# A change to a kernel

A Trainium2 kernel in raw Bass. Each change is traced through the code before it is run; then its result is given, and at the end why.

## The inputs

From the reference program:

~~~python
kernel_name = 'mk_gnn_preln_d2_gnn_r32_376f50'
~~~

The reference program's inputs, by name, type and shape:

~~~text
x: float32 [50000, 128]
src: int32 [25000]
dst: int32 [25000]
edge_attr_64: float32 [25000, 64]
L0_gnn_W_embed: float32 [128, 128]
L0_gnn_a_src: float32 [4, 32]
L0_gnn_a_dst: float32 [4, 32]
L0_gnn_W_lin: float32 [128, 128]
L0_gnn_bias: float32 [128]
L1_gnn_W1: float32 [320, 128]
L1_gnn_b1: float32 [128]
L1_gnn_W2: float32 [128, 128]
L1_gnn_b2: float32 [128]
L1_gnn_Wa: float32 [64, 1]
L1_gnn_ba: float32 [1]
~~~

## The kernel

This version passes the check below. Parts that the changes do not touch are left out, as marked.

~~~python
from contextlib import ExitStack
import concourse.bass as bass
from concourse import mybir
F32 = mybir.dt.float32
BF16 = mybir.dt.bfloat16
I32 = mybir.dt.int32
U8 = mybir.dt.uint8
ALU = mybir.AluOpType
ACT = mybir.ActivationFunctionType
AX_X = mybir.AxisListType.X
P = 128
D = 128
# ... lines 13 to 15 left out
ROWS = 8
NODES_PER_IT = P * ROWS
# ... lines 18 to 20 left out
def gnn_program(nc, x, src, dst, bond, w_embed, a_src, a_dst, w_lin, bias0, w1, b1, w2, b2, wa, ba, out):
    N = x.shape[0]
    E = src.shape[0]
    BOND = bond.shape[1]
    COLS = -(-E // P)
    COLS += -COLS % COLS_PER_IT
    ITS = COLS // COLS_PER_IT
    FULL = E // COLS
    TAIL = E - FULL * COLS
    LAST = FULL
    assert FULL == P - 1 and 0 < TAIL < COLS and ITS % 2 == 1
    assert ITS == -(-N // NODES_PER_IT) and (NODES_PER_IT * ITS - N) % ROWS == 0
    PAD = N + P - 1
    def node0(it):
        return N - NODES_PER_IT if isinstance(it, int) and it == ITS - 1 else NODES_PER_IT * it
    def past(k):
        return not isinstance(k, int) or k > 0
    ROWS_OUT = N + 4 * P
    W = 2 * D
    halves = out.rearrange("n (s d) -> (n s) d", s=2)
    bonds2 = nc.dram_tensor("bond_rows", (2 * P * COLS, BOND), F32, kind="Internal").ap()
    bonds = bonds2[0:P * COLS, :]
# ... lines 43 to 49 stand in the diff
            return ctx.enter_context(nc.sbuf_tensor(name, shape, dt))
        def sem(name):
            return ctx.enter_context(nc.semaphore(name))
        ps = [ctx.enter_context(nc.psum_tensor(f"bank{i}", [P, 512], F32)) for i in range(8)]
        G4 = COLS_PER_IT
        HW = D + HEADS
        H = sb("H", [P, COLS * HW])
        H3 = H[:, :].rearrange("p (j w) -> p j w", w=HW)
        Z = H3[:, :, D:HW]
        BD = sb("BD", [P, COLS * BOND])
        XE = sb("XE", [P, 2, COLS_PER_IT, 2, D])
        XN = sb("XN", [P, 2, ROWS, D])
        R = sb("R", [P, 16, D])
        TS = sb("TS", [P, 2, 512])
        O = sb("O", [P, 2, ROWS, D])
        BS = sb("BS", [P, 2, COLS_PER_IT, D])
        key0i = BD[:, 0:COLS].bitcast(I32)
        key1i = BD[:, COLS:2 * COLS].bitcast(I32)
# ... lines 68 to 74 left out
        Rw = R[:, :, :].rearrange("p t d -> p (t d)")
# ... lines 76 to 91 left out
        ones = BD[:, 12032:12032 + P]
# ... lines 93 to 97 left out
        w2s = BD[:, 12288:12288 + D]
        abr = BD[:, 11776:11776 + 2 * D].rearrange("p (k d) -> p k d", k=2)
        zeros = BD[:, 11520:11520 + 2 * D]
        wabr = BD[:, 12416:12416 + BOND]
        babr = sb("babr", [P, 1])
        b1c = sb("b1c", [P, 1])
        brow, rest = (BD[0:3, 8704 + n * 2 * D:8704 + (n + 1) * 2 * D].rearrange("p (n d) -> p n d", n=2) for n in range(2))
        high, mid = (BD[0:3, 9216 + n * D:9216 + (n + 1) * D].bitcast(BF16).rearrange("p (n d) -> p n d", n=2) for n in range(2))
        b3 = sb("b3", [3, 2, 512], BF16)
        on3 = sb("on3", [3, P], BF16)
        LN = 24
        st = sb("st", [P, 4, LN // 2, 6])
        std = sb("std", [P, 4, LN])
        rstd = sb("rstd", [P, 4, LN])
        nmr = sb("nmr", [P, 4, LN])
# ... lines 113 to 115 left out
        count = BD[:, 512:512 + (2 * NCH + 1) * COLS].rearrange("p (n j) -> p n j", j=COLS)
        hit = BD[:, 2304:2304 + CH * COLS]
        lane = BD[:, 10240:10240 + COLS]
        left = BD[:, 10496:10496 + COLS]
        rank = BD[:, 10752:10752 + COLS].bitcast(I32)
        pairs = BD[:, 11008:11008 + 2 * COLS].bitcast(I32).rearrange("p (j s) -> p j s", s=2)
        falls = BD[:, 9760:9760 + COLS]
        rank1 = sb("rank1", [P, 1], I32)
        pair1 = sb("pair1", [P, 2], I32)
        unsorted = sb("unsorted", [P, 1], I32)
        down = sb("down", [P, 1])
        Nf = XN[:, :, :, :].rearrange("p u r d -> p (u r d)")
        Xf = XE[:, :, :, :, :].rearrange("p u c s d -> p (u c s d)")
        Of = O[:, :, :, :].rearrange("p u r d -> p (u r d)")
        Bf = BS[:, :, :, :].rearrange("p u c d -> p (u c d)")
        hend, emask, rsrc, bond1 = *(Bf[:, n * COLS:(n + 1) * COLS] for n in range(3)), Bf[:, 920:920 + BOND]
        sidx = Bf[:, 3 * COLS:4 * COLS].bitcast(I32)
        breaks = Bf[:, 4 * COLS:5 * COLS + 1]
        pen, penn = breaks[:, 0:COLS], breaks[:, 1:COLS + 1]
        def col(j):
# ... lines 136 to 142 stand in the diff
        def edge(it, g):
            return G4 * (it - AHEAD) + g
        def edge_gathers(pool, it, landed, first=False):
            for c in range(G4):
# ... lines 147 to 158 stand in the diff
            eng.dma_start(idx0[:, s, :], bass.AP(tensor=keys.tensor, offset=0, ap=[[COLS, P], [1, G4]])).then_inc(ld_first, 16)
        ix_known, ix_again, ld_again = sem("ix_known"), sem("ix_again"), sem("ld_again")
        pads_set, tri_init, consts, zeroed, wchain = (sem(n) for n in (
            "pads_set", "tri_init", "consts", "zeroed", "wchain"))
        (checked, summed, order_known, ld_all, ranks_ready, rank_copied, rank_go, ranked_out, ld_ranked, lanes_set, counted) = (
            sem(n) for n in ("checked", "summed", "order_known", "ld_all", "ranks_ready", "rank_copied", "rank_go", "ranked_out",
                             "ld_ranked", "lanes_set", "counted"))
        dummy_rows, b_parts = sem("dummy_rows"), sem("b_parts")
        bond_tail, bond_rows, bond_zero, ld_unranked = (sem(n) for n in ("bond_tail", "bond_rows", "bond_zero", "ld_unranked"))
        def setup_sync(sp):
            load_first(sp, 0, src)
            sp.wait_ge(pads_set, 3)
            for t, a in ((key0i, dst), (key1i, src)):
                sp.dma_start(t[0:SPLIT, :], a[0:SPLIT * COLS].rearrange("(p j) -> p j", j=COLS)).then_inc(ld_idx, 16)
                sp.dma_start(t[SPLIT:FULL, :], a[SPLIT * COLS:FULL * COLS].rearrange("(p j) -> p j", j=COLS)).then_inc(ld_idx, 16)
# ... lines 174 to 182 left out
            with sp.If(flag > 0):
                sp.dma_start(H[:, 0:E].bitcast(I32), dst.rearrange("(o e) -> o e", o=1).to_broadcast([P, E])).then_inc(ld_all, 16)
# ... lines 185 to 193 left out
        def setup_scalar(act):
# ... lines 195 to 201 left out
            act.dma_start(brow[:, 0, :], bias0.rearrange("(o c) -> o c", o=1).to_broadcast([3, D])).then_inc(ld_bias, 16)
            act.dma_start(brow[:, 1, :], b2.rearrange("(o c) -> o c", o=1).to_broadcast([3, D])).then_inc(ld_bias, 16)
            act.dma_start(wes[:, 0:D], w_embed).then_inc(ld_w, 16)
            act.dma_start(wls[:, 0:D], w_lin).then_inc(ld_w, 16)
            act.dma_start(abr[:, 0, :], a_src.rearrange("(o h) d -> o (h d)", o=1).to_broadcast([P, D])).then_inc(ld_w, 16)
            act.dma_start(abr[:, 1, :], a_dst.rearrange("(o h) d -> o (h d)", o=1).to_broadcast([P, D])).then_inc(ld_w, 16)
# ... lines 208 to 211 left out
            act.dma_start(wabr[:, :], wa.rearrange("c o -> o c").to_broadcast([P, BOND])).then_inc(ld_w, 16)
            act.dma_start(babr[:, :], ba.rearrange("(o c) -> o c", o=1).to_broadcast([P, 1])).then_inc(ld_w, 16)
            with nc.allow_non_contiguous_dma(reason="a bias per partition"):
                act.dma_start(b1c[:, :], b1.rearrange("(p o) -> p o", o=1)).then_inc(ld_w, 16)
        def setup_gpsimd(pool):
# ... lines 217 to 231 left out
            with pool.If(pool.value_load(unsorted[0:1, 0:1]) > 0):
# ... lines 233 to 236 left out
                with pool.Fori(0, COLS) as j:
                    nc.gpsimd.tensor_copy(rank1[:, :], rank[:, bass.ds(j, 1)]).then_inc(rank_copied, 1)
                    nc.gpsimd.tensor_copy(pair1[:, :], pairs[:, bass.ds(j, 1), :].rearrange("p o s -> p (o s)")).then_inc(rank_copied, 1)
                    nc.gpsimd.tensor_copy(bond1[:, :], H[:, bass.ds(j * BOND, BOND)]).then_inc(rank_copied, 1)
                    pool.wait_ge(rank_copied, 3 * j + 3)
                    pool.sem_inc(rank_go, 1)
                    pool.indirect_dma_start(ranked, bass.IndirectOffsetOnAxis(rank1[:, 0:1], 0), pair1[:, :], None,
                                            bounds_check=lim, oob_is_err=True).then_inc(ranked_out, 16)
                    pool.indirect_dma_start(bonds, bass.IndirectOffsetOnAxis(rank1[:, 0:1], 0), bond1[:, :], None,
# ... lines 246 to 256 left out
        def setup_vector(dve):
# ... lines 258 to 269 left out
            nc.vector.memset(st[:, :, :, :], 0.0)
# ... lines 271 to 284 left out
            link(nc.vector.tensor_tensor(rest, brow, high, ALU.subtract))
            link(nc.vector.tensor_copy(mid, rest))
            nc.vector.tensor_scalar(brow, high, ident[0:3, 0:1], None, ALU.mult)
            link(nc.vector.tensor_tensor(rest, rest, mid, ALU.subtract))
            link(nc.vector.scalar_tensor_tensor(brow, mid, ident[0:3, 1:2], brow, ALU.mult, ALU.add))
            for layer in range(2):
                c = 3 + layer
                nc.vector.scalar_tensor_tensor(b3[:, layer, 0:c * D].rearrange("p (c d) -> p c d", d=D),
                                               rest[:, layer, :].unsqueeze(1).to_broadcast([3, c, D]), ident[0:3, 2:3],
                                               brow[:, layer, :].unsqueeze(1).to_broadcast([3, c, D]), ALU.mult, ALU.add
# ... lines 295 to 298 left out
            with dve.If(dve.value_load(unsorted[0:1, 0:1]) > 0):
# ... lines 300 to 311 left out
                with dve.Fori(0, COLS) as j:
                    k = key0[:, bass.ds(j, 1)]
# ... lines 314 to 319 left out
                    for c in range(NCH):
                        keys = H[:, c * CH * COLS:(c + 1) * CH * COLS]
                        before = ltri[:, P + c * CH:P + (c + 1) * CH].rearrange("p (q o) -> p q o", o=1).to_broadcast([P, CH, COLS])
                        chain_j(nc.vector.scalar_tensor_tensor(hit, keys, k, ltri[:, 0:1].to_broadcast([P, CH * COLS]),
                                                               ALU.is_lt, ALU.mult, accum_out=count[:, c, bass.ds(j, 1)]))
                        chain_j(nc.vector.scalar_tensor_tensor(hit3, keys.rearrange("p (q j) -> p q j", j=COLS), k, before,
                                                               ALU.is_equal, ALU.mult, accum_out=count[:, NCH + c, bass.ds(j, 1)]))
                    chain_j(nc.vector.tensor_scalar(left, lane, lane[:, bass.ds(j, 1)], None, ALU.is_lt))
                    chain_j(nc.vector.scalar_tensor_tensor(hit[:, 0:COLS], key0[:, :], k, left, ALU.is_equal, ALU.mult,
                                                           accum_out=count[:, 2 * NCH, bass.ds(j, 1)]))
# ... lines 330 to 346 left out
        stc = st[:, 0, :, :]
        st3 = st[:, :, :, :].rearrange("p u t (s m) -> p u (t s) m", s=2)
        sa, var = (Nf[:, n * 16:(n + 1) * 16].rearrange("p (u t) -> p u t", u=2) for n in range(2))
        sm, sc = Nf[:, 32:40], Nf[:, 40:48]
        def mean_of(slot):
            return st3[:, slot, :, 1]
        def spread_of(slot):
            return st3[:, slot, :, 2]
        def stats(tile_ap, t):
            return nc.vector.bn_stats(stc[:, t, :], tile_ap)
        def moments(link, par, lo, hi, done):
            link(nc.vector.tensor_tensor(sm[:, lo:hi], stc[:, lo:hi, 1], stc[:, lo:hi, 4], ALU.subtract))
            nc.vector.tensor_tensor(sa[:, par, lo:hi], stc[:, lo:hi, 1], stc[:, lo:hi, 4], ALU.add)
            nc.vector.tensor_tensor(sc[:, lo:hi], stc[:, lo:hi, 2], stc[:, lo:hi, 5], ALU.add)
            link(nc.vector.tensor_tensor(sm[:, lo:hi], sm[:, lo:hi], sm[:, lo:hi], ALU.mult))
            nc.vector.scalar_tensor_tensor(var[:, par, lo:hi], sm[:, lo:hi], D / 4.0, sc[:, lo:hi], ALU.mult, ALU.add).then_inc(done, 1)
        def scales(link, par, lo, hi, done):
            link(nc.vector.reciprocal(rstd[:, par, lo:hi], std[:, par, lo:hi]))
            nc.vector.scalar_tensor_tensor(nmr[:, par, lo:hi], sa[:, par, lo:hi], -0.5, rstd[:, par, lo:hi],
                                           ALU.mult, ALU.mult).then_inc(done, 1)
        def root(par, lo, hi, done):
            nc.scalar.activation(std[:, par, lo:hi], var[:, par, lo:hi], ACT.Sqrt, bias=epsc[:, 0:1], scale=1.0 / D).then_inc(done, 1)
        def upto(it, last):
# ... lines 370 to 382 stand in the diff
            "l0_var", "l0_std", "l0_norm", "l0_edge_rows", "l0_node_rows"))
        t_ready, ts_ready, mm_done, h_taken, out_taken = (sem(n) for n in (
            "l0_transposed", "l0_ts", "l0_products", "l0_h_taken", "l0_out_taken"))
        h1_ready, rows_done = sem("l0_h1"), sem("l0_rows")
        prepared, vchain = sem("l0_prepared"), sem("l0_vchain")
        psT, psA, psB = ps[0:2], ps[2:4], ps[4:8]
        def every4(eng, body):
            for it in range(ITS):
                body(it, it % 4, it // 4)
        def nodes(it):
            return 0 <= it < ITS
        def edges(it):
            return AHEAD <= it < STOP
        def ahead(it):
            return it < ITS
        def rows_turn(it):
            return ITS + (1, 2, 4)[it - ITS]
        def late_turn(it):
            return ITS + (3, 5, 6)[it - ITS]
        def edge_turns(it):
            return it // 4 + (it % 4 >= AHEAD)
        def rows_stored(eng, *slots):
            for u in slots:
                for half in range(2):
# ... lines 407 to 413 stand in the diff
        def rows_sync(sp, flag):
# ... lines 415 to 424 stand in the diff
                if nodes(it - 3):
                    store(it - 3, 1)
                if nodes(it - 2):
                    store(it - 2, 0)
# ... lines 429 to 436 stand in the diff
                    n = E // PIECES
                    sp.dma_start(bonds2[bass.ds(flag * (P * COLS) + it * n, n), :].rearrange("e c -> (e c)").rearrange("(a m) -> a m", a=P),
                                 bond[it * n:(it + 1) * n, :].rearrange("e c -> (e c)").rearrange("(a m) -> a m", a=P)
# ... lines 440 to 448 stand in the diff
            def link(ins):
                links[0] += 1
                ins.then_inc(prepared, 1)
                dve.wait_ge(prepared, links[0])
            def measure(it, lo, hi):
                u, last = it % 4, None
                for pair in range(lo, hi):
                    g = pair // 2
                    if not (edges(it) if pair % 2 else nodes(it)):
                        continue
                    if pair == 0:
                        dve.wait_ge(ld_xn[u], 16 * (it // 4 + 1))
# ... lines 461 to 478 stand in the diff
                nc.vector.reciprocal(rstd[:, u, lo:hi], std[:, u, lo:hi]).then_inc(vchain, 1)
                dve.wait_ge(vchain, turn)
                nc.vector.scalar_tensor_tensor(nmr[:, u, lo:hi], mean_of(u)[:, lo:hi], -1.0, rstd[:, u, lo:hi],
                                               ALU.mult, ALU.mult).then_inc(norm_ready, 1)
            def source_scales(it):
                nc.vector.tensor_copy(rsrc[:, edge(it, 0):edge(it, G4)], rstd[:, it % 4, SRC:16:4])
            def take(it, g):
# ... lines 486 to 505 stand in the diff
                nc.vector.tensor_scalar(hmask[:, :], key0[:, :], key0[:, 0:1], None, ALU.is_equal)
                link(nc.vector.tensor_tensor(same[:, 1:COLS], key0[:, 1:COLS], key0[:, 0:COLS - 1], ALU.is_equal))
                nc.vector.tensor_scalar(e[:, 0:COLS - 1], nsame[:, 0:COLS - 1], -1.0, 1.0, ALU.mult, ALU.add)
                link(nc.vector.tensor_scalar(e[:, COLS - 1:COLS], key0[:, COLS - 1:COLS], nextf[:, 0:1], None, ALU.not_equal))
                link(nc.vector.tensor_tensor(hends, e, hmask[:, :], ALU.mult))
            def scatter_rows():
                nc.vector.tensor_reduce(hashead[:, :], hends, AX_X, ALU.add)
                link(nc.vector.tensor_tensor(emask[:, :], e, hends, ALU.subtract))
                nc.vector.tensor_scalar(nextf[:, :], hashead[:, :], -far, far, ALU.mult, ALU.add)
                link(nc.vector.tensor_scalar(off, emask[:, :], -far, far, ALU.mult, ALU.add))
                nc.vector.tensor_tensor(sidx[:, :], off, key0[:, :], ALU.add)
                link(nc.vector.tensor_tensor(hidx[:, :], nextf[:, :], key0[:, 0:1], ALU.add))
                nc.vector.tensor_scalar(key1[:, :], key1[:, :], 2.0, 1.0, ALU.mult, ALU.add)
            def logit_weights():
                dve.wait_ge(ld_w, 16 * 11)
                for k, res in ((0, wes[:, D:D + HEADS]), (1, wls[:, D:D + HEADS])):
                    prod = BD[:, 10752 + k * D:10752 + (k + 1) * D]
# ... lines 523 to 529 left out
            rs4 = rsrc.unsqueeze(2).to_broadcast([P, COLS, HEADS])
# ... lines 531 to 563 left out
            def body(it):
                if it:
                    take(it - 1, G4 - 1)
                if edges(it):
# ... lines 568 to 572 left out
                if edges(it + 1) and not ahead(it + 1):
                    measure(it + 1, 4, 8).then_inc(var_ready, 1)
                if ahead(it + 1):
                    scales((it + 1) % 4, 0, LN if nodes(it - 2) else 16, it + 2)
                    if edges(it + 1):
# ... lines 578 to 591 left out
                if edges(it + 1):
# ... lines 593 to 604 left out
                if edges(it + 1):
# ... lines 606 to 623 left out
                if edges(it + 1):
# ... lines 625 to 629 left out
                if edges(it + 2) and not ahead(it + 2):
# ... lines 631 to 652 left out
            for n in range(2):
                hs = slice(2 * n, 2 * n + 2)
                nc.vector.tensor_tensor(Z[:, :, hs], Z[:, :, hs], run[:, :, hs], ALU.subtract).then_inc(s_shift, 1)
# ... lines 656 to 660 left out
            link(last)
            for h in range(HEADS):
                last = nc.vector.tensor_tensor_scan(run[:, ::-1, h], nsame[:, ::-1], run[:, ::-1, h], 0.0, ALU.mult, ALU.max)
            link(last)
        def rows_scalar(act):
            def take_h(it, g):
                act.wait_ge(mm_done, G4 * it + g + 1)
                nc.scalar.copy(H3[:, edge(it, g):edge(it, g) + 1, :], psA[g % 2][:, 0:HW].unsqueeze(1)).then_inc(h_taken, 1)
            def root(u, lo, hi, turn):
                act.wait_ge(var_ready, turn)
                nc.scalar.activation(std[:, u, lo:hi], spread_of(u)[:, lo:hi], ACT.Sqrt, bias=epsc[:, 0:1],
                                     scale=1.0 / D).then_inc(std_ready, 1)
            def scale_nodes(it, g):
                u = it % 4
                if g % 2 == 0 and nodes(it - 4):
# ... lines 676 to 690 stand in the diff
            def body(it):
                for g in range(G4):
                    act.wait_ge(t_ready, G4 * it + g + 1)
                    if G4 * it + g >= 2:
                        act.wait_ge(mm_done, G4 * it + g - 1)
                    lo, hi = 0 if nodes(it) else 2 * D, 4 * D if edges(it) else 2 * D
                    nc.scalar.activation(TS[:, g % 2, lo:hi], psT[g % 2][:, lo:hi], ACT.Relu).then_inc(ts_ready, 1)
                    if g == 0 and edges(it - 1):
                        take_h(it - 1, G4 - 1)
                    if g and edges(it):
                        take_h(it, g - 1)
                    if g < 2 and nodes(it):
                        scale_nodes(it, g + 2)
                    if g >= 2 and nodes(it + 1):
                        scale_nodes(it + 1, g - 2)
# ... lines 706 to 713 left out
                    if g == 1 and edges(it + 1) and not ahead(it + 1):
# ... lines 715 to 724 left out
                    act.wait_ge(dummy_rows, 16 * 4)
                    act.wait_ge(bond_tail, 16)
                body(it)
            take_h(STOP - 1, G4 - 1)
            nc.scalar.activation(std[:, 0, 0:1], epsc[:, :], ACT.Exp)
            for n in range(2):
                hs = slice(2 * n, 2 * n + 2)
                act.wait_ge(s_shift, n + 1)
                nc.scalar.activation(Z[:, :, hs], Z[:, :, hs], ACT.Exp).then_inc(s_exp, 1)
        def rows_tensor(pe):
            def flip(it, g):
                u = it % 4
                if edges(it):
                    pe.wait_ge(re_ready, edge(it, g) + 1)
                if nodes(it):
# ... lines 740 to 746 stand in the diff
            def product(it, g):
                a, b, t = psA[g % 2], psB[g], TS[:, g % 2, :]
                if it:
                    pe.wait_ge(out_taken, G4 * it + g - 3)
                if edges(it) and edge(it, g) >= 2:
                    pe.wait_ge(h_taken, edge(it, g) - 1)
                lo, hi = 0 if nodes(it) else 2 * D, 3 * D + HEADS if edges(it) else 2 * D
                nc.tensor.matmul(b[:, lo:hi], on3[:, :], b3[:, 0, lo:hi], start=True, stop=False, skip_group_check=True)
                pe.wait_ge(ts_ready, G4 * it + g + 1)
                if edges(it):
                    nc.tensor.matmul(a[:, 0:D + HEADS], t[:, SRC * D:(SRC + 1) * D], wes[:, :], start=True, stop=True, skip_group_check=True)
                if nodes(it):
                    for r in range(2):
                        last = nc.tensor.matmul(b[:, r * D:(r + 1) * D], t[:, r * D:(r + 1) * D], wls[:, 0:D],
                                                start=False, stop=r == 1 and not edges(it), skip_group_check=True)
                if edges(it):
                    last = nc.tensor.matmul(b[:, 2 * D:3 * D + HEADS], t[:, DST * D:(DST + 1) * D], wls[:, :],
# ... lines 764 to 775 left out
        RO4 = [BD[:, a:a + 1024].rearrange("p (c w) -> p c w", w=W) for a in (3072, 0, 1024, 2048)]
        HR, TAILROW = BD[:, 8192:8448], BD[:, 8448:8576]
        DG = [BD[:, 8704 + u * 512:9216 + u * 512].rearrange("p (c q) -> p c q", q=P) for u in range(4)]
        TW, JOIN = BD[:, 10752:10752 + HW], BD[:, 10884:10884 + D]
        rec = BD[:, 11012:11076].rearrange("p (n c h) -> p n c h", n=4, h=HEADS)
        small = BD[:, 11076:11108].rearrange("p (n h) -> p n h", h=HEADS)
        tot, drop = small[:, 0:2, :], small[:, 2:4, :]
        w_head, w_tail, denom = small[:, 4, :], TW[:, D:HW], small[:, 5, :]
        m_h, m_t = (Nf[:, 512 + n * 256:768 + n * 256] for n in range(2))
        p_h, p_t = (Nf[:, 1024 + n * 256:1280 + n * 256] for n in range(2))
        carry_mask, tail_mask = Nf[:, 1536:1664], Nf[:, 1664:1792]
        work = Xf.rearrange("p (s h q) -> p s h q", s=2, q=256)
        sc_done = [sem(f"sc_done{u}") for u in range(4)]
        st_h = [sem(f"sc_kept{u}") for u in range(4)]
        (sc_x1, sc_var, sc_std, sc_norm, sc_h1, sc_rows, sc_chain, sc_carry, sc_heads, sc_tail, sc_tailrow) = (
            sem("sc_" + n) for n in ("x1", "var", "std", "norm", "h1", "rows", "chain", "carry", "heads",
                                     "tail", "tail_row"))
        sc_diag, sc_dgo, sc_picked, sc_keys, sc_ends, sc_drop, sc_weights, sc_masks, sc_tailw = (sem("sc_" + n) for n in (
            "diagonals", "diag_go", "picked", "keys", "ends", "drop", "weights", "masks", "tail_weighed"))
# ... lines 795 to 801 stand in the diff
        def load_bonds(sp, it, u):
            sp.dma_start(BC4[u], bonds.rearrange("(p j) c -> p (j c)", j=COLS)[:, bass.ds(blk(it) * (G4 * BOND), G4 * BOND)]
                         ).then_inc(ld_c[u], 16)
        def sums_sync(sp):
            def body(it, u, k):
                sp.wait_ge(sc_h1, it + 1)
                sp.wait_ge(sc_picked, it + 1)
                sp.sem_inc(sc_lgo, 1)
                if upto(it, ITS - 2):
                    sp.wait_ge(sc_x1, it + 2)
                else:
                    sp.wait_ge(sc_tailw, 1)
                sp.dma_start(H3[:, bass.ds(it * G4, G4), 0:D], RO4[u][:, :, 0:D]).then_inc(st_h[u], 16)
                if upto(it, ITS - 5):
                    load_base(sp, it + 4, u)
# ... lines 817 to 826 left out
        def sums_vector(dve):
# ... lines 828 to 832 left out
            def body(it, u, k):
# ... lines 834 to 839 left out
                at = bass.ds(it * G4, G4)
                hv = H3[:, at, 0:D]
                pv = Z[:, at, :].unsqueeze(3).to_broadcast([P, G4, HEADS, HD])
                h3 = hv.rearrange("p c (h d) -> p c h d", d=HD)
                after = bass.ds(it * G4 + G4, G4)
                def step(c):
                    j = it * G4 + c
                    left_of = col(j if isinstance(it, int) and j == 0 else j - 1)
                    mark(nc.vector.scalar_tensor_tensor(H[:, col(j)], H[:, left_of], same[:, bass.ds(j, 1)], H[:, col(j)],
# ... lines 849 to 851 left out
                if before:
                    dve.wait_ge(sc_std, it)
                    mark(nc.vector.reciprocal(rstd[:, prev, 0:G4], std[:, prev, 0:G4]))
                else:
                    mark(nc.vector.memset(rstd[:, prev, 0:G4], 0.0))
                need(2)
                step(0)
                if before:
                    mark(nc.vector.tensor_tensor(rstd[:, prev, 0:G4], rstd[:, prev, 0:G4], emask[:, bass.ds(it * G4 - G4, G4)],
                                                 ALU.mult))
                else:
                    mark(nc.vector.memset(nmr[:, prev, 0:G4], 0.0))
# ... lines 864 to 869 left out
                if before:
                    nc.vector.scalar_tensor_tensor(nmr[:, prev, 0:G4], mean_of(prev)[:, 0:G4], -1.0, rstd[:, prev, 0:G4],
                                                   ALU.mult, ALU.mult).then_inc(sc_norm, 1)
                if more:
                    mark(nc.vector.tensor_tensor(rec[:, 2 + par, :, :], rec[:, par, :, :],
                                                 rsrc[:, after].unsqueeze(2).to_broadcast([P, G4, HEADS]), ALU.mult))
# ... lines 876 to 888 left out
                dve.wait_ge(ld_b[u], 16 * (k + 1))
# ... lines 890 to 892 left out
                nc.vector.tensor_tensor(RO4[u][:, :, D:W], hv, BS4[u], ALU.add).then_inc(sc_x1, 1)
                if before:
                    dve.wait_ge(sc_h1, it)
                    last4 = RO4[(u + 3) % 4]
                    nc.vector.tensor_tensor(last4[:, :, D:W], last4[:, :, D:W], last4[:, :, 0:D], ALU.add).then_inc(sc_rows, 1)
                dve.wait_ge(sc_x1, it + 1)
                for pair in range(2):
                    last = nc.vector.bn_stats(st[:, par, pair, :], RO4[u][:, 2 * pair:2 * pair + 2, D:W].rearrange("p c d -> p d c"))
# ... lines 901 to 912 left out
            def join_weights(at):
# ... lines 914 to 928 left out
                for s, m in enumerate((p_h, p_t)):
                    for half in range(2):
                        last = nc.vector.tensor_tensor(work[:, s, :, half * P:(half + 1) * P],
                                                       ps[1 + half][:, :].rearrange("p (h q) -> p h q", q=P),
                                                       m[:, half * P:(half + 1) * P].unsqueeze(1).to_broadcast([P, HEADS, P]), ALU.add)
# ... lines 934 to 937 left out
                nc.vector.tensor_tensor(drop[:, 0, :], edge_max[:, 0, :], tot[:, 0, :], ALU.subtract)
                nc.vector.tensor_tensor(drop[:, 1, :], edge_max[:, 1, :], tot[:, 1, :], ALU.subtract).then_inc(sc_drop, 1)
# ... lines 940 to 948 left out
            mark(nc.vector.tensor_tensor(rec[:, 3, :, :], rec[:, 1, :, :], rsrc[:, 0:G4].unsqueeze(2).to_broadcast([P, G4, HEADS]),
# ... lines 950 to 959 left out
            def per_head(v):
                return v.unsqueeze(2).to_broadcast([P, HEADS, HD])
# ... lines 962 to 964 left out
            link(nc.vector.reciprocal(rstd[:, 0, 0:G4], std[:, 0, 0:G4]))
            link(nc.vector.tensor_tensor(rstd[:, 0, 0:G4], rstd[:, 0, 0:G4], emask[:, COLS - G4:COLS], ALU.mult))
            nc.vector.scalar_tensor_tensor(nmr[:, 0, 0:G4], mean_of(0)[:, 0:G4], -1.0, rstd[:, 0, 0:G4],
# ... lines 968 to 977 left out
            link(nc.vector.tensor_tensor(HR[:, D:W], ps[6][:, 0:D], JOIN, ALU.add))
            link(stats(HR[:, D:W], 0))
            moments(link, 1, 0, 1, sc_var)
            dve.wait_ge(sc_h1, ITS)
            nc.vector.tensor_tensor(RO4[0][:, :, D:W], RO4[0][:, :, D:W], RO4[0][:, :, 0:D], ALU.add).then_inc(sc_rows, 1)
            dve.wait_ge(sc_std, ITS + 1)
            link(nc.vector.reciprocal(rstd[:, 1, 0:1], std[:, 1, 0:1]))
            link(nc.vector.tensor_tensor(rstd[:, 1, 0:1], rstd[:, 1, 0:1], hashead[:, :], ALU.mult))
            nc.vector.scalar_tensor_tensor(nmr[:, 1, 0:1], sa[:, 1, 0:1], -0.5, rstd[:, 1, 0:1],
                                           ALU.mult, ALU.mult).then_inc(sc_norm, 1)
            dve.wait_ge(sc_h1, ITS + 1)
            nc.vector.tensor_tensor(HR[:, D:W], HR[:, D:W], HR[:, 0:D], ALU.add).then_inc(sc_rows, 1)
            dve.wait_ge(sc_tail, 1)
            nc.vector.tensor_copy(TAILROW, ps[7][:, 0:D]).then_inc(sc_tailrow, 1)
        def sums_tensor(pe):
# ... lines 993 to 995 left out
            for q in range(2):
                last = nc.tensor.transpose(ps[0][:, q * P:(q + 1) * P], key0[:, q * (COLS - 1):q * (COLS - 1) + 1].to_broadcast([P, P]),
                                           ident[:, :])
            last.then_inc(sc_keys, 1)
            for q in range(2):
                for h in range(HEADS):
                    last = nc.tensor.transpose(ps[1 + q][:, h * P:(h + 1) * P], edge_max[:, q, h:h + 1].to_broadcast([P, P]),
                                               ident[:, :])
            last.then_inc(sc_ends, 1)
            def body(it, u, k):
                pe.wait_ge(sc_diag, it + 1)
                pe.wait_ge(sc_x1, it + 1)
                for c in range(G4):
                    first = isinstance(it, int) and it == 0 and c == 0
                    final = isinstance(it, int) and it == ITS - 1 and c == G4 - 1
                    nc.tensor.matmul(ps[6][:, 0:D], DG[u][:, c, :], BS4[u][:, c, :], start=first, stop=final, skip_group_check=True)
# ... lines 1012 to 1019 left out
        def sums_scalar(act):
            def root(par, lo, hi, spread):
                nc.scalar.activation(std[:, par, lo:hi], spread, ACT.Sqrt, bias=epsc[:, 0:1], scale=1.0 / D).then_inc(sc_std, 1)
            def diagonals(it, u):
                act.sem_inc(sc_dgo, 1)
                for c in range(G4):
                    last = nc.scalar.activation(DG[u][:, c, :], ident[:, :], ACT.Copy, scale=hend[:, bass.ds(it * G4 + c, 1)])
                last.then_inc(sc_diag, 1)
            def body(it, u, k):
# ... lines 1029 to 1036 left out
                for c in range(G4):
                    last = nc.scalar.activation(RO4[u][:, c, 0:D], RO4[u][:, c, D:W], ACT.Relu, bias=nmr[:, par, c:c + 1],
                                                scale=rstd[:, par, c:c + 1])
# ... lines 1040 to 1051 left out
            nc.scalar.activation(HR[:, 0:D], HR[:, D:W], ACT.Relu, bias=nmr[:, 1, 0:1], scale=rstd[:, 1, 0:1]).then_inc(sc_h1, 1)
        def sums_gpsimd(pool):
            lim = pool.to_reg(ROWS_OUT - 1)
            rows_stored(pool, 0, 1, 2, 3)
            def body(it, u, k):
                pool.wait_ge(sc_rows, it + 1)
                for c in range(G4):
                    pool.indirect_dma_start(out, bass.IndirectOffsetOnAxis(sidx[:, it * G4 + c:it * G4 + c + 1], 0), RO4[u][:, c, :], None,
# ... lines 1060 to 1062 left out
            pool.indirect_dma_start(out, bass.IndirectOffsetOnAxis(hidx[:, 0:1], 0), HR, None,
# ... lines 1064 to 1067 left out
        XD2 = [BD[:, 7168 + u * 512:7680 + u * 512] for u in range(2)]
        XS4 = [XE[:, u, 2 * v:2 * v + 2, :, :].rearrange("p c s d -> p (c s) d") for u in range(2) for v in range(2)]
        HS, BT, HID, MS = (Nf[:, n * 512:(n + 1) * 512] for n in range(4))
        S2 = [O[:, u, :, :].rearrange("p r d -> p (r d)") for u in range(2)]
        UPD = [BS[:, u, :, :].rearrange("p c d -> p (c d)") for u in range(2)] + [TS[:, u, :] for u in range(2)]
        junk = Rw[:, 0:768]
        cnt, tt, kcol, kdif = (Rw[:, 768 + 4 * n:772 + 4 * n] for n in range(4))
        bprod = Rw[:, 1024:1024 + G4 * BOND]
        HDST = Rw[:, 1280:1280 + G4 * D]
# ... lines 1077 to 1079 left out
        S4 = [BD[:, 2048 + n * 2048:4096 + n * 2048] for n in range(2)]
        junk4, upto4 = BD[:, 256:256 + 10 * P], BD[:, 1536:1536 + G4 * P]
# ... lines 1082 to 1092 left out
        srow = BD[0:1, 9216:9216 + len(ROWED) * P].bitcast(I32)
        ocol = BD[:, 12160:12160 + len(ROWED)].bitcast(I32)
        flat = halves.bitcast(U8).rearrange("n c -> (n c)").rearrange("(o c) -> o c", o=1)
        XR2 = [BD[:, n * D:(n + 1) * D] for n in range(2)]
# ... lines 1097 to 1103 left out
        def messages_sync(sp):
            regs = []
            def fetch_rows(it):
                for k, n in enumerate(ROWED):
# ... lines 1108 to 1112 left out
                    for r in range(P * turn // SPAN, P * (turn + 1) // SPAN):
                        if r % LOADED == 0:
                            regs[:] = [sp.alloc_register(f"row{k}_{r + n}") for n in range(LOADED)]
                            sp.load(regs, srow[:, k * P + r:k * P + r + LOADED])
                        at = sp.snap(regs[r % LOADED], donate=True, min_val=0, max_val=2 * (N - 1) * ROWB)
                        sp.dma_start(XR2[k % 2][r:r + 1, :].bitcast(U8), flat[:, bass.ds(at, ROWB)]).then_inc(ld_r[k % 2], 16)
# ... lines 1119 to 1132 left out
        def messages_gpsimd(pool):
            def fetch(it, c):
                u, j = it % 4, blk(it) * G4 + c
                pool.indirect_dma_start(XS4[u][:, c, :], None, halves, bass.IndirectOffsetOnAxis(gidx[:, j, 0:1], 0),
                                        bounds_check=None, oob_is_err=False).then_inc(ld_s[u], 16)
            def body(it, u, k):
# ... lines 1139 to 1142 left out
                for part in parts:
# ... lines 1144 to 1146 left out
                    for c in part:
                        pool.indirect_dma_start(halves, bass.IndirectOffsetOnAxis(sx[:, (u + 1) % 4, c:c + 1], 0),
# ... lines 1149 to 1161 left out
        def messages_vector(dve):
            FILLS = 5
            STEPS = FILLS + 3
            def fill(it, u, base):
# ... lines 1166 to 1176 left out
                for c in reversed(range(G4)):
# ... lines 1178 to 1182 left out
                    else:
                        v = mark(nc.vector.scalar_tensor_tensor(H[:, col(j)], H[:, col(j + 1)], nsame[:, bass.ds(j, 1)], H[:, col(j)],
                                                                ALU.mult, ALU.add))
                    if c < G4 - 1:
                        last = nc.vector.scalar_tensor_tensor(xd[:, (c + 1) * D:(c + 2) * D], HR[:, 0:D], hmask[:, bass.ds(j + 1, 1)],
                                                              H[:, col(j + 1)], ALU.mult, ALU.add)
                dve.wait_ge(ms_chain, v)
                nc.vector.scalar_tensor_tensor(xd[:, 0:D], HR[:, 0:D], hmask[:, bass.ds(q * G4, 1)],
                                               H[:, col(q * G4)], ALU.mult, ALU.add).then_inc(ms_fill, 1)
                return v
            def weigh(it, u, k, base):
                dve.wait_ge(ld_c[u], 16 * (k + 1))
                nc.vector.tensor_tensor(bprod.rearrange("p (c b) -> p c b", b=BOND), BC4[u].rearrange("p (c b) -> p c b", b=BOND),
                                        wabr[:, :].unsqueeze(1).to_broadcast([P, G4, BOND]), ALU.mult).then_inc(ms_chain, 1)
# ... lines 1197 to 1203 left out
            def wide_keys(it, u):
                for c in range(G4):
                    kc = key1[:, bass.ds(blk(it) * G4 + c, 1)]
# ... lines 1207 to 1210 left out
            def pair_keys(it, u):
                for c in range(G4):
                    kc = key1[:, bass.ds(blk(it) * G4 + c, 1)]
# ... lines 1214 to 1219 left out
            def match(it, u, early, reused, base):
# ... lines 1221 to 1233 left out
                k4 = key1[:, bass.ds(q * G4, G4)]
                link(nc.vector.tensor_tensor(kdif, spare[:, :], k4, ALU.subtract))
# ... lines 1236 to 1267 left out
        def messages_scalar(act):
            def columns(it):
                nc.scalar.copy(kcol, key1[:, bass.ds(blk(it) * G4, G4)]).then_inc(ms_col, 1)
# ... lines 1271 to 1288 left out
            def take_hidden(it):
# ... lines 1290 to 1292 left out
                nc.scalar.activation(HID, bH[:, :], ACT.Relu, bias=b1c[:, 0:1]).then_inc(ms_hidr, 1)
# ... lines 1294 to 1332 left out
        def messages_tensor(pe):
            def keys(it, u, k):
# ... lines 1335 to 1340 left out
                for c in range(G4):
                    last = nc.tensor.transpose(bK[u % 2][:, c * D:(c + 1) * D], kcol[:, c:c + 1].to_broadcast([P, P]), ident[:, :])
                last.then_inc(ms_keys, 1)
                for c in range(G4):
                    last = nc.tensor.transpose(bB[0:BOND, c * D:(c + 1) * D], BC4[u % 4][:, c * BOND:(c + 1) * BOND], ident[:, :])
# ... lines 1346 to 1353 left out
            def flip(it, u, k):
# ... lines 1355 to 1357 left out
                for c in range(G4):
                    rows = XS4[u % 4][:, c, :]
                    if by_rows(it, c):
                        n = ROWED.index(it)
                        pe.wait_ge(ld_r[n % 2], 16 * P * (n // 2 + 1))
                        rows = XR2[n % 2]
                    last = nc.tensor.transpose(bS[:, c * D:(c + 1) * D], rows, ident[:, :])
# ... lines 1365 to 1462 left out
def kernel(**inputs):
# ... lines 1464 to 1469 left out
    for name in _INS:
        a = _np.ascontiguousarray(inputs[name])
        arrays[f"in_{name}_dram"] = a
        args.append(nc.dram_tensor(f"in_{name}_dram", a.shape, _mybir.dt.from_np(a.dtype), kind="ExternalInput").ap())
    n = inputs["x"].shape[0]
    args.append(nc.dram_tensor("out_0_dram", (n + 512, 256), _mybir.dt.float32, kind="ExternalOutput").ap())
# ... lines 1476 to 1478 left out
~~~

## The check

Each version is built for the chip and then run in the instruction-level simulator with its race detector on. The run must end, and the outputs must be finite and agree with the reference within bounds. A version can fail by a data race, a semaphore race, a deadlock, NaN or inf, wrong values, a read of memory that it has not written, or a refusal by the build. The simulator fills memory that was never written with NaN and refuses most reads of bytes that still belong to an earlier tile.

## Change 1, to the kernel above

~~~diff
--- before.py
+++ after.py
@@ -43,7 +43,7 @@
     PIECES = 50
     assert E % PIECES == 0 and E // PIECES * BOND % P == 0
     ranked = nc.dram_tensor("ranked_edges", (P * COLS, 2), I32, kind="Internal").ap()
-    spill = nc.dram_tensor("base_rows", (P, COLS * D), F32, kind="Internal").ap()
+    spill = nc.dram_tensor("base_rows", (P, COLS * W), F32, kind="Internal").ap()
     ctx = ExitStack()
     with ctx:
         def sb(name, shape, dt=F32):
@@ -136,7 +136,7 @@
             return bass.ds(j * HW, D)
         AHEAD = 3
         STOP = ITS + AHEAD
-        XA = [t.rearrange("p (g q d) -> p g q d", g=G4, q=4) for t in (Nf, Of, Rw, Xf)]
+        XA = [t.rearrange("p (h q g d) -> p h q g d", h=2, q=4, g=2) for t in (Nf, Of, Rw, Xf)]
         ld_xn = [sem(f"l0_nodes{u}") for u in range(4)]
         ld_xe = [[sem(f"l0_gathered{u}{c}") for c in range(G4)] for u in range(4)]
         N0, N1, DST, SRC = range(4)
@@ -147,12 +147,12 @@
                 if it >= AHEAD + 4:
                     pool.wait_ge(out_taken, G4 * (it - 4) + c + 1)
                 for s in range(2):
-                    pool.indirect_dma_start(XA[it % 4][:, c, SRC - s, :], None, x,
+                    pool.indirect_dma_start(XA[it % 4][:, c // 2, SRC - s, c % 2, :], None, x,
                                             bass.IndirectOffsetOnAxis(idx0[:, s, c:c + 1] if first else gidx[:, edge(it, c), s:s + 1], 0),
                                             bounds_check=None, oob_is_err=False).then_inc(landed[c], 16)
         def load_nodes(sp, it):
-            sp.dma_start(XA[it % 4][:, :, 0:2, :].rearrange("p g q d -> p g (q d)"),
-                         x[node0(it):node0(it) + NODES_PER_IT, :].rearrange("(p g r) c -> p g (r c)", g=G4, r=2)
+            sp.dma_start(XA[it % 4][:, :, 0:2, :, :].rearrange("p h q g d -> p h (q g d)"),
+                         x[node0(it):node0(it) + NODES_PER_IT, :].rearrange("(p h k) c -> p h (k c)", h=2, k=4)
                          ).then_inc(ld_xn[it % 4], 16)
         ld_idx, ld_w, ld_bias, ld_first = sem("ld_idx"), sem("ld_w"), sem("ld_bias"), sem("ld_first")
         def load_first(eng, s, keys):
@@ -370,13 +370,14 @@
             return not isinstance(it, int) or it <= last
         run = ZD[:, :, :]
         s_shift, s_exp = sem("sm_shifted"), sem("sm_exp")
-        BS4 = [BD[:, 4096 + u * 512:4608 + u * 512].rearrange("p (c d) -> p c d", d=D) for u in range(4)]
+        BW4 = [BD[:, 4096 + u * 1024:5120 + u * 1024].rearrange("p (c w) -> p c w", w=W) for u in range(4)]
+        BS4 = [t[:, :, D:W] for t in BW4]
         ld_b = [sem(f"sc_base{u}") for u in range(4)]
         def cols_of(it):
-            return bass.ds(it * G4 * D, G4 * D)
+            return bass.ds(it * G4 * W, G4 * W)
         def load_base(sp, it, u):
-            sp.dma_start(BS4[u].rearrange("p c d -> p (c d)"), spill[:, cols_of(it)]).then_inc(ld_b[u], 16)
-        OT = [BD[:, u * 3072:(u + 1) * 3072].rearrange("p (g w) -> p g w", g=G4) for u in range(4)]
+            sp.dma_start(BW4[u].rearrange("p c w -> p (c w)"), spill[:, cols_of(it)]).then_inc(ld_b[u], 16)
+        OT = [BD[:, u * 3072:(u + 1) * 3072].rearrange("p (h r g s d) -> p h r g s d", h=2, r=3, g=2, s=2) for u in range(4)]
         st_o = [[sem(f"l0_stored{u}{half}") for half in range(2)] for u in range(4)]
         st_b = [sem(f"l0_spilled{u}") for u in range(4)]
         var_ready, std_ready, norm_ready, re_ready, rn_ready = (sem(n) for n in (
@@ -407,7 +408,7 @@
                     eng.wait_ge(st_o[u][half], 16 * (ITS // 4 + 2 * (u == (ITS - 1) % 4)))
                 eng.wait_ge(st_b[u], 16 * (ITS // 4 + (u == (STOP - 1) % 4)))
         def base_rows(u, g):
-            return OT[u][:, g, 0:4 * D].rearrange("p (r s d) -> p r s d", r=2, s=2)[:, :, 1, :]
+            return OT[u][:, g // 2, 0:2, g % 2, 1, :]
         def rows_gpsimd(pool):
             for it in range(AHEAD + 1, STOP):
                 edge_gathers(pool, it, ld_xe[it % 4])
@@ -415,10 +416,10 @@
             def store(it, half):
                 u = it % 4
                 sp.wait_ge(rows_done, 2 * it + half + 1)
-                rows = out[node0(it):node0(it) + NODES_PER_IT, :].rearrange("(p g r) w -> p g (r w)", g=G4, r=2)
+                rows = out[node0(it):node0(it) + NODES_PER_IT, :].rearrange("(p h k) w -> p h (k w)", h=2, k=4)
                 p0 = (NODES_PER_IT * ITS - N) // ROWS if it == ITS - 1 else 0
                 for lo, hi in ((p0, 32), (32, P)) if p0 else ((0, P),):
-                    sp.dma_start(rows[lo:hi, 2 * half:2 * half + 2, :], OT[u][lo:hi, 2 * half:2 * half + 2, 0:4 * D]
+                    sp.dma_start(rows[lo:hi, half, :], OT[u][lo:hi, half, 0:2, :, :, :].rearrange("p r g s d -> p (r g s d)")
                                  ).then_inc(st_o[u][half], 16)
             for it in range(STOP):
                 u = it % 4
@@ -429,8 +430,8 @@
                 if edges(it) or nodes(it + 4):
                     sp.wait_ge(out_taken, G4 * (it + 1))
                 if edges(it):
-                    sp.dma_start(spill[:, edge(it, 0) * D:edge(it, G4) * D].rearrange("p (c d) -> p c d", c=G4),
-                                 OT[u][:, :, 5 * D:6 * D]).then_inc(st_b[u], 16)
+                    sp.dma_start(spill[:, edge(it, 0) * W:edge(it, G4) * W].rearrange("p (h m) -> p h m", h=2),
+                                 OT[u][:, :, 2, :, :, :].rearrange("p h g s d -> p h (g s d)")).then_inc(st_b[u], 16)
                 if nodes(it + 4):
                     load_nodes(sp, it + 4)
                 if it < PIECES:
@@ -440,9 +441,10 @@
                                  ).then_inc(bond_rows, 16)
             for u in range(4):
                 sp.wait_ge(st_b[u], 16 * (ITS // 4 + (u == (STOP - 1) % 4)))
-            for half in range(2):
-                sp.wait_ge(st_o[1][half], 16 * (ITS // 4))
             for n in range(4):
+                if n % 2 == 0:
+                    for half in range(2):
+                        sp.wait_ge(st_o[1 + n // 2][half], 16 * (ITS // 4))
                 load_base(sp, n, n)
         def rows_vector(dve):
             links = [0]
@@ -461,18 +463,21 @@
                     if pair % 2:
                         dve.wait_ge(ld_xe[u][g], 32 * edge_turns(it))
                     q = 2 * (pair % 2)
-                    last = nc.vector.bn_stats(st[:, u, pair, :], XA[u][:, g, q:q + 2, :].rearrange("p q d -> p d q"))
+                    last = nc.vector.bn_stats(st[:, u, pair, :], XA[u][:, g // 2, q:q + 2, g % 2, :].rearrange("p q d -> p d q"))
                 return last
             def measure_rows(it, g):
                 dve.wait_ge(out_taken, G4 * it + g + 1)
                 return nc.vector.bn_stats(st[:, (it + 3) % 4, 8 + g, :], base_rows(it % 4, g).rearrange("p r d -> p d r"))
             def center_src(it):
                 u = it % 4
-                nc.vector.tensor_tensor(XA[u][:, :, SRC, :], XA[u][:, :, SRC, :],
-                                        mean_of(u)[:, SRC:16:4].unsqueeze(2).to_broadcast([P, G4, D]), ALU.subtract)
+                rows = XA[u][:, :, SRC, :, :]
+                nc.vector.tensor_tensor(rows, rows, mean_of(u)[:, SRC:16:4].rearrange("p (h g) -> p h g", h=2).unsqueeze(3)
+                                        .to_broadcast([P, 2, 2, D]), ALU.subtract)
             def scale_dst(it, g):
                 u, t = it % 4, 4 * g + DST
-                nc.vector.tensor_scalar(OT[u][:, g, 4 * D:5 * D], XA[u][:, g, DST, :], rstd[:, u, t:t + 1], nmr[:, u, t:t + 1],
+                if g == 0 and edges(it - 4):
+                    dve.wait_ge(st_b[u], 16 * edge_turns(it - 4))
+                nc.vector.tensor_scalar(OT[u][:, g // 2, 2, g % 2, 0, :], XA[u][:, g // 2, DST, g % 2, :], rstd[:, u, t:t + 1], nmr[:, u, t:t + 1],
                                         ALU.mult, ALU.add).then_inc(re_ready, 1)
             def scales(u, lo, hi, turn):
                 dve.wait_ge(std_ready, turn)
@@ -486,20 +491,18 @@
                 u = it % 4
                 if nodes(it) and nodes(it - 4) and g % 2 == 0:
                     dve.wait_ge(st_o[u][g // 2], 16 * (it // 4))
-                if edges(it - 4) and g == 0:
-                    dve.wait_ge(st_b[u], 16 * edge_turns(it - 4))
                 dve.wait_ge(mm_done, G4 * it + g + 1)
                 lo, hi = 0 if nodes(it) else 2, 3 if edges(it) else 2
                 b = psB[g]
                 if edges(it):
                     nc.vector.tensor_copy(ZD[:, edge(it, g):edge(it, g) + 1, :], b[:, 3 * D:3 * D + HEADS].unsqueeze(1))
-                nc.vector.tensor_tensor(OT[u][:, g, :].rearrange("p (r s d) -> p r s d", r=3, s=2)[:, lo:hi, 1, :],
-                                        b[:, lo * D:hi * D].rearrange("p (r d) -> p r d", d=D), XA[u][:, g, lo:hi, :],
+                nc.vector.tensor_tensor(OT[u][:, g // 2, lo:hi, g % 2, 1, :],
+                                        b[:, lo * D:hi * D].rearrange("p (r d) -> p r d", d=D), XA[u][:, g // 2, lo:hi, g % 2, :],
                                         ALU.add).then_inc(out_taken, 1)
             def add_rows(it, half):
                 dve.wait_ge(h1_ready, 2 * it + half + 1)
-                rows = OT[it % 4][:, 2 * half:2 * half + 2, 0:4 * D].rearrange("p g (r s d) -> p g r s d", r=2, s=2)
-                nc.vector.tensor_tensor(rows[:, :, :, 1, :], rows[:, :, :, 1, :], rows[:, :, :, 0, :], ALU.add).then_inc(rows_done, 1)
+                rows = OT[it % 4][:, half, 0:2, :, :, :].rearrange("p r g s d -> p (r g) s d")
+                nc.vector.tensor_tensor(rows[:, :, 1, :], rows[:, :, 1, :], rows[:, :, 0, :], ALU.add).then_inc(rows_done, 1)
             far = float(2 ** 20)
             e, off, hends = BD[:, 9760:9760 + COLS], BD[:, 9956:9956 + COLS], BD[:, 10240:10240 + COLS]
             def edge_ends():
@@ -676,15 +679,15 @@
                     act.wait_ge(st_o[u][g // 2], 16 * (it // 4))
                 for r in range(2):
                     t = 4 * g + r
-                    last = nc.scalar.activation(OT[u][:, g, 2 * r * D:(2 * r + 1) * D], XA[u][:, g, r, :], ACT.Identity,
+                    last = nc.scalar.activation(OT[u][:, g // 2, r, g % 2, 0, :], XA[u][:, g // 2, r, g % 2, :], ACT.Identity,
                                                 bias=nmr[:, u, t:t + 1], scale=rstd[:, u, t:t + 1])
                 last.then_inc(rn_ready, 1)
             def normal_rows(it, g):
                 u, slot = it % 4, (it + 3) % 4
                 for r in range(2):
                     t = 16 + 2 * g + r
-                    w = 2 * r * D
-                    last = nc.scalar.activation(OT[u][:, g, w:w + D], OT[u][:, g, w + D:w + 2 * D], ACT.Relu,
+                    row = OT[u][:, g // 2, r, g % 2, :, :]
+                    last = nc.scalar.activation(row[:, 0, :], row[:, 1, :], ACT.Relu,
                                                 bias=nmr[:, slot, t:t + 1], scale=rstd[:, slot, t:t + 1])
                 if g % 2:
                     last.then_inc(h1_ready, 1)
@@ -740,7 +743,7 @@
                     pe.wait_ge(rn_ready, G4 * it + g + 1)
                 if G4 * it + g >= 2:
                     pe.wait_ge(ts_ready, G4 * it + g - 1)
-                rows = (OT[u][:, g, 0:D], OT[u][:, g, 2 * D:3 * D], OT[u][:, g, 4 * D:5 * D], XA[u][:, g, SRC, :])
+                rows = (*(OT[u][:, g // 2, r, g % 2, 0, :] for r in range(3)), XA[u][:, g // 2, SRC, g % 2, :])
                 for q in range(0 if nodes(it) else 2, 4 if edges(it) else 2):
                     last = nc.tensor.transpose(psT[g % 2][:, q * D:(q + 1) * D], rows[q], ident[:, :])
                 last.then_inc(t_ready, 1)
@@ -795,7 +798,7 @@
         sc_lgo = sem("sc_load_go")
         sc_gathers = sem("sc_gather_indices")
         FETCH = 4
-        BC4 = [BD[:, 6144 + u * 256:6400 + u * 256] for u in range(4)]
+        BC4 = [BD[:, 11108 + u * 256:11364 + u * 256] for u in range(4)]
         ld_c = [sem(f"ms_bonds{u}") for u in range(4)]
         def blk(it):
             return it * -1 + (ITS - 1)
~~~

### Trace

1. Diff in order.
- `spill` widens from COLS*D to COLS*W floats per partition.
- `XA` goes from (g q d) to (h q g d), over Nf, Of, Rw, Xf.
- `edge_gathers` and `load_nodes` are re-indexed to match.
- `BS4` (4096..6144 of BD) becomes the upper half of `BW4` (4096..8192). `cols_of` and `load_base` use W.
- `OT` goes from (g w) to (h r g s d), same 3072 columns.
- `base_rows`, `store`, the spill store, `measure`, `center_src`, `scale_dst`, `take`, `add_rows`, `scale_nodes`, `normal_rows` and `flip` are re-indexed.
- The spill store now carries s=0 as well as s=1.
- The `st_b` wait moves from `take` to `scale_dst`.
- End of `rows_sync`: st_o[1] before bases 0 and 1, st_o[2] before bases 2 and 3.
- `BC4` moves from 6144..7168 to 11108..12132.

2. Constants. `off` at 9956 directly follows `e` at 9760, which suggests COLS=196, so ITS=49 and STOP=52. BD is COLS*BOND; BOND=64 gives 12544, and `wabr` at 12416..12480 fits. N=50000 gives 176 surplus rows, p0=22. These values satisfy the asserts.

3. Node numbering. `load_nodes` puts row 8p+4h+k at h*1024 + k*128, where q*256+g*128 makes k=2q+g. Each per-partition run is 512 floats on both sides. `flip` transposes OT[h, r, g%2, 0] and `take` adds XA[h, r, g%2], the same node. `store` writes (r g s d) to (k w) with k=2r+g, w=(s d). Numbering therefore agrees from load to store. A store side is [p, 1024]: r stride 512, g 256, s 128, contiguous. For it=48 the split 22..32 and 32..128 still gives two increments per half.

4. Statistics slots. `measure` takes pair 2g+(0 or 1) and q:q+2 at [h, :, g%2], so slots stay 4g+q, which `scale_nodes` (4g+r), `scale_dst` (4g+DST) and `center_src` (SRC:16:4, split into h g, g index 2h+g) read. `measure_rows` slot 8+g yields 16+2g+r, matching `normal_rows`. Consistent.

5. Operand shapes. Is `center_src` with [P,2,2,128] too deep? It has three free dimensions; the Trainium skill's DVE operand page describes tensor_tensor's layout as three 3-D patterns, so three suffice. `take` has one PSUM input, b, and XA from SBUF. `add_rows` merges r (512) and g (256) into one step, leaving [P,4,128].

6. Spill contents. `OT[u][:, :, 2]` per h is g, s, d = 512 floats. Column c=2h+g lands at c*256, s=1 at D:W of it, which is `BS4`. Are the s=0 bytes written? `scale_dst(it,g)` writes [h,2,g%2,0] for every edge it before `flip` may read it, and the store waits `out_taken` ≥ 4(it+1), incremented later on DVE after mm_done. Written. Edge turns 3..51 cover columns 0..195, so later loads meet no unwritten DRAM.

7. Overwrite of s=0. The store of it=3 reads OT[3] s=0; the next writer is `scale_dst(7,0)`. It now has `dve.wait_ge(st_b[u], 16 * edge_turns(it - 4))`: edge_turns(3)=0+1=1, value 16. For it=8, edge_turns(4)=1, value 16. For it=51, edge_turns(47)=11+1=12, value 192, the twelfth spill of slot 3. The full multiple of 16 is what is needed, and the next spill of that slot cannot be issued until this turn's `out_taken`.

8. Removed wait in `take`. It guarded [.,2,.,1] against the spill. `take(it,0)` waits mm_done, whose transposes wait re_ready from `scale_dst(it,...)`; those sit earlier in DVE order, behind the moved wait. For `take` of a turn without edges, hi=2 and r=2 is untouched. Covered.

9. Does the earlier wait lock up? Spill it-4 on SP follows store(it-7,1) and store(it-6,0) and waits out_taken of it-4. `scale_dst(it)` has its call in omitted lines; it is needed by PE turn it. DVE's `take(it-4,3)` is in body(it-3), and the half-0 rows_done for it-6 belongs before that. For it=51 this is SP turn 47, with stores 44 and 45. The late turns 48's rows come at SP turn 50, after the last st_b that `scale_dst` needs. The printed lines show no cycle.

10. Base loads. BW4[0], [1] = 4096..6144, inside OT[1] (3072..6144). BW4[2], [3] = 6144..8192, inside OT[2] (6144..9216). st_o[1] counts its 1..45, twelve; st_o[2] counts 2..46, twelve; both waited as 16*12. st_b of all four slots is waited first: 12, 12, 12, 13 spills. That chain covers DVE and PE uses of edge turns 49 and 50, and the DRAM read after write.

11. BW4 against sums views: RO4 0..4096, BW4 4096..8192, HR 8192, TAILROW ends 8576, DG 8704..10752, TW to 10884, JOIN to 11012, rec to 11076, small to 11108, BC4 11108..12132. No overlap. XD2 (7168..8192) lies on BW4[3], but its DVE writes come in messages, after DVE waited for ps[6], hence after PE's reads of every BS4.

12. BC4 over old `zeros`, `abr` and part of `ones` (12032..12160)? OT[3] (9216..12288) already overwrites those in the rows phase, so they are dead. `ocol` starts at 12160, srow at 9216, w2s at 12288. Lines 1077 to 1079 and 1082 to 1092 are left out, and so are the calls of `load_bonds`. DVE writes rec, also in OT[3], in sums, so OT[3] has to be released before that; the exact chain is not printed.

13. Setup bytes still live at first OT writes. `zeros` 11520..11776, likely feeding the dummy rows: before, it was g=3 node bytes; now h=1, r=1, g=1 is 10752+768=11520..11776, again g=3 only, behind the same ACT wait on dummy_rows. The g=3 edge bytes remain 12032..12288. `e` 9760 is now touched by ACT's r=1, g=0 at 9728..9856, which waits for norm_ready from DVE; `edge_ends` is DVE work, its call site is left out. Setup lines are left out too.

14. `load_base` refills in sums: SP waits sc_x1 it+2, and sc_picked it+1, so both readers of BS4[u] are done before both halves are rewritten.

15. Weighing. Every printed index map closes, and the newly exposed s=0 bytes are the riskiest access, closed by the wait in `scale_dst`. Remaining risk is in unseen setup lines and BC4's new place. The forecast is a pass.

Verdict before the run: it passes the check (chance of passing: 82 in 100).

### Result

The version passed the check. It also gave the right result on a Trainium2 chip.

## Why change 1 passed

A near version failed with a data race:

~~~text
RaceCondition: Single-core race (core 0)
WRITE(BD) without proper synchronization with prior op READ(BD) that updates l0_spilled3 to 192, but this WRITE only waited on l0_spilled3 >= 176. The prior op is SDMA packets on HWDGE queue of SP (qSPDynamicHW) engines 0,1,2,3,4,5,6,7,8,9,10,11,12,13,14,15 (#243 on engine 0).
Prior Instruction I-739 :  SP DMACopy wait:S[l0_out_taken]>=192 out=[dt.float32@base_rows_set+45056:[[50176, 128], [512, 2], [1, 512]]] in=[dt.float32@BD_set+10240:[[12544, 128], [1536, 2], [1, 512]]] queue=qSPDynamicHW mode=Copy oob_is_err=True cce_op=AluOpType.bypass single_packet=False ant_dge_precooked=True  update:S[l0_spilled3]+=16
[cut]
~~~

From that version to this one:

~~~diff
--- before.py
+++ after.py
@@ -476,4 +476,6 @@
             def scale_dst(it, g):
                 u, t = it % 4, 4 * g + DST
+                if g == 0 and edges(it - 4):
+                    dve.wait_ge(st_b[u], 16 * edge_turns(it - 4))
                 nc.vector.tensor_scalar(OT[u][:, g // 2, 2, g % 2, 0, :], XA[u][:, g // 2, DST, g % 2, :], rstd[:, u, t:t + 1], nmr[:, u, t:t + 1],
                                         ALU.mult, ALU.add).then_inc(re_ready, 1)
@@ -490,6 +492,4 @@
                 if nodes(it) and nodes(it - 4) and g % 2 == 0:
                     dve.wait_ge(st_o[u][g // 2], 16 * (it // 4))
-                if edges(it - 4) and g == 0:
-                    dve.wait_ge(st_b[u], 16 * edge_turns(it - 4))
                 dve.wait_ge(mm_done, G4 * it + g + 1)
                 lo, hi = 0 if nodes(it) else 2, 3 if edges(it) else 2
~~~

The change makes the spill store read `OT[u][:, :, 2, :, :, :]`, so it also reads the s=0 halves that `scale_dst` writes. Before, it read only `5 * D:6 * D`, written by `take`. The earliest overwrite of a spilled slot thus moves ahead to `scale_dst(it, 0)`. It is held by `dve.wait_ge(st_b[u], 16 * edge_turns(it - 4))`, placed before the write.

The near version kept that wait in `take`. Its message fits the code. Source `BD_set+10240` is 9216 + 1024, the r=2 block of `OT[3]`. Destination offset 45056 is 176 × 256, so column 176 and turn 47. `l0_out_taken` >= 192 is 4 × 48, and the twelfth spill of slot 3 raises `l0_spilled3` to 192. The writer had seen only 176, the value `take(47, 0)` waits for. It is likely `scale_dst(51, ...)`; the part of the message shown does not name the writer. `take(51, 0)` would have waited for 192, but its `mm_done` depends on `re_ready` from `scale_dst(51, 0)`, so at least that write came before the wait.

The rule comes from the message and from the Trainium skill's DMA page: of a DMA's own completion count, only the full value shows that it is done with its bytes. The moved line waits for 12 × 16 = 192 at turn 51, and `take` stays covered through `re_ready` and `mm_done`.

The trace in hindsight. The forecast was right. Step 7 decided it: it named the s=0 overwrite, the moved wait and the value 192 for turn 51, and 192 is the count that the near version's message gives for the spill of turn 47. Step 8 correctly closed the wait's removal from `take`. Step 9 has one slip: "48's rows come at SP turn 50" holds for half 0 only; `store(it - 3, 1)` puts half 1 at SP turn 51. The conclusion stands, since the waits in `scale_dst` need spills only up to turn 47. The message confirms step 2's sizes: row pitch 12544, and 50176 = 196 × 256. Steps 9, 12, 13 and 14 rested partly on left-out lines: the call places of `scale_dst`, `edge_ends` and `load_bonds`, the remaining setup lines, and who increments `sc_picked`. The pass shows no fault at those places in the simulator, and the chip's result was right.

To carry over. When a store is widened to read bytes that an earlier instruction of the next turn overwrites, find the first writer of every newly read byte and check that the wait for the store's full count stands before that writer.
